# A change to a kernel

A Trainium2 kernel in raw Bass. Each change is traced through the code before it is run; then its result is given, and at the end why.

## The kernel

This version passes the check below. Parts that the changes do not touch are left out, as marked.

~~~python
import math
import concourse.bass as bass
from concourse import mybir
from contextlib import ExitStack
FP32 = mybir.dt.float32
BF16 = mybir.dt.bfloat16
I32 = mybir.dt.int32
ALU = mybir.AluOpType
ACT = mybir.ActivationFunctionType
AX = mybir.AxisListType
P = 128
class Signal:
    def __init__(self, sem, per_layer, before=0):
        self.sem, self.per_layer, self.before = sem, per_layer, before
    def at(self, layer, k):
        return layer * self.per_layer + (self.before + k)
class Chain:
    def __init__(self, eng, sem):
        self.eng, self.sem, self.n = eng, sem, 0
    def step(self, ins):
        ins.then_inc(self.sem, 1)
        self.n += 1
    def wait(self):
        self.eng.wait_ge(self.sem, self.n)
    def restart(self):
        if self.n:
            self.wait()
            self.eng.sem_clear(self.sem)
            self.n = 0
def slot_plan(n_nodes, n_edges, n_tiles):
    mean = (n_edges - n_nodes) / n_nodes
    tail, law, beyond = 1.0, math.exp(-mean), []
    for k in range(4 * int(mean) + 64):
        tail -= law
        beyond.append(n_nodes * max(tail, 0.0))
        law *= mean / (k + 1)
    plan = []
    for t in range(n_tiles):
        most = 0.05 if t == 0 else P * t
        plan.append(next(k for k, b in enumerate(beyond) if b <= most))
    return [max(k, 8) for k in plan[::-1]]
def build(nc, x, src, dst, w_p, b_p, w_q, w_h, w_u, w_mix, v_cols, out):
    N, D = x.shape
    L = w_mix.shape[0]
    E = src.shape[0]
    T = -(-N // P)
    NP = T * P
    LAST = N - (T - 1) * P
    PADS = NP - N
    EP, EC = 125, E // 125
    HC = 25
    HCH = EC // HC
    PLAN = slot_plan(N, E, T)
    KW = PLAN[T - 1]
    LENT = PLAN[0]
    PLAN[T - 1] = KW - LENT
    assert PADS and PLAN[T - 1] > 0
    STRIDE = 8
    WL = KW + STRIDE
    NW = -(-(E // STRIDE + 1) // 16) * 16
    RW = D + KW + 4
    NODE, DEG, ARCS, START = (KW + i for i in range(4))
    BATCHES = [(0, 7), (7, 13), (13, 19), (19, T)]
    SP_LEN = STRIDE * (NW - 1) + WL
    BINS = 64
    BB = BINS // 4
    GW = 4
    GROUPS = []
    for t in range(T):
        full, rest = divmod(PLAN[t], GW)
        k0 = 0
        sizes = [GW] + [rest] * (rest > 0) + [GW] * (full - 1)
        if t == T - 1:
            full, rest = divmod(PLAN[t] - 1, GW)
            sizes = [GW] + [rest] * (rest > 0) + [GW] * (full - 1) + [1]
        for j, nk in enumerate(sizes):
            GROUPS.append((t, j, k0, nk))
            k0 += nk
    NG = len(GROUPS)
    R = 16
    W = 2 * D + 1
    slot_before, slot_total = [], [0] * R
    for n, (_, _, _, nk) in enumerate(GROUPS):
        slot_total[n % R] += 16 * nk
        slot_before.append(slot_total[n % R])
    tile_groups = [[n for n, g in enumerate(GROUPS) if g[0] == t] for t in range(T)]
    END = {tile_groups[t][-1]: t for t in range(T)}
    CLOSE = {tile_groups[t][-1 - (t == T - 1)]: t for t in range(T)}
    CH = [(c, min(4, T - c)) for c in range(0, T, 4)]
    NC = len(CH)
    INV_N = 1.0 / N
    BN_EPS, LN_EPS, STD_EPS, SLOPE, DELTA = 1e-5, 1e-5, 1e-30, 0.01, 4.0
    ctx = ExitStack()
    with ctx:
        def sb(name, shape, dt=FP32):
            return ctx.enter_context(nc.sbuf_tensor(name, shape, dt))
        def sem(name):
            return ctx.enter_context(nc.semaphore(name))
        src_pad = nc.dram_tensor("src_pad", [SP_LEN], I32).ap()
        windows = nc.dram_tensor("windows", [NW, WL], I32).ap()
        rank_dram = nc.dram_tensor("rows_by_rank", [NP, RW], FP32).ap()
        p0_table = nc.dram_tensor("p_by_node", [NP, W], FP32).ap()
        p_table = nc.dram_tensor("p_by_rank", [NP, 2 * D], FP32).ap()
# ... lines 104 to 108 left out
        plan_sb = sb("plan_sb", [P, T])
# ... lines 110 to 126 left out
        arcs_nat = sb("arcs_nat", [P, T])
        index = sb("index", [P, T, KW + 4], I32)
        node_f = sb("node_f", [P, T])
        deg_r = sb("deg_r", [P, T])
        g_r = sb("g_r", [P, T])
        self_w = sb("self_w", [P, T])
        rdeg = sb("rdeg", [P, T])
        amp = sb("amp", [P, T])
        att = sb("att", [P, T])
        x_r = sb("x_r", [P, T, D])
        hT = sb("hT", [P, NP])
        uT = sb("uT", [P, NP])
        base = sb("base", [P, T, 5, D])
        TOP, SQR, LOW, S1, S2 = range(5)
        base_flat = base[:, :, :, :].rearrange("p t a d -> p (t a d)")
        G = sb("G", [P, R, GW, W])
        G_flat = G[:, :, :, :].rearrange("p r k f -> p (r k f)")
        def carver(flat, size):
            taken = [0]
            def carve(n):
                at = taken[0]
                taken[0] += n
                assert taken[0] <= size
                return flat[:, at:at + n]
            return carve
# ... lines 152 to 212 left out
        ps = ctx.enter_context(nc.psum_tensor("ps", [P, 8, 512], FP32))
        run = ps[:, 0:2, :].rearrange("p b (k f) -> p (b k) f", f=2 * D)
        low, top = (ps[:, b, :].rearrange("p (k d) -> p k d", d=D) for b in (3, 6))
        s_const = sem("constants_set")
        s_dst = sem("dst_loaded")
        s_plan = sem("plan_set")
        s_srcp = sem("src_padded")
        s_win = sem("windows_laid")
        s_digits = sem("digit_hots")
        s_hist = sem("digit_hots_used")
        s_cnt = sem("degrees_counted")
        s_deg = sem("degrees_copied")
        s_pre = sem("degree_prefixes")
# ... lines 226 to 234 left out
        s_infor = sem("indices_by_rank_loaded")
# ... lines 236 to 267 left out
        gathered = [Signal(sem(f"gathered{i}"), slot_total[i]) for i in range(R)]
        dve_used = Signal(sem("groups_compared"), NG)
        rank_kept = Signal(sem("ranks_kept"), NG)
# ... lines 271 to 307 left out
        p_copied = Signal(sem("p_squared"), NC, before=NC)
        p_stored = Signal(sem("p_stored"), 16 * NC)
# ... lines 310 to 318 left out
        def rows_out(c):
            return 16 * sum(CH[i][1] for i in range(c % 2, c + 1, 2))
        block = ctx.enter_context(nc.Block())
        def hot(t):
            return slice(t * P, (t + 1) * P)
        def cols(c):
            t0, nt = CH[c]
            return slice(t0 * P, (t0 + nt) * P)
        def over_bins(ap):
            return ap.rearrange("p (q f) -> p q f", q=4)
        @block.sync
        def _(sp):
            sp.dma_start(dst_i[:, :], dst.rearrange("(p c) -> p c", p=EP)).then_inc(s_dst, 16)
            sp.wait_ge(s_const, 1)
            sp.dma_start(src_pad[0:E].rearrange("(p c) -> p c", p=EP),
                         src.rearrange("(p c) -> p c", p=EP)).then_inc(s_srcp, 16)
            sp.dma_start(src_pad[E:SP_LEN].rearrange("(a c) -> a c", a=1), zeros_i[:, :]).then_inc(s_srcp, 16)
            sp.dma_start(w_p_sb[:, :], w_p[0]).then_inc(s_wc, 16)
            sp.dma_start(b_p_sb[:, :], b_p[0:1, :].to_broadcast([P, D])).then_inc(s_wc, 16)
            sp.wait_ge(s_srcp, 32)
            sp.dma_start(windows, bass.AP(tensor=src_pad.tensor, offset=0,
                                          ap=[[STRIDE, NW], [1, WL]])).then_inc(s_win, 16)
            sp.wait_ge(s_xpad, 1)
            sp.dma_start(rows[:, 0:T - 1, 0:D],
                         x[0:(T - 1) * P, :].rearrange("(t p) d -> p t d", p=P)).then_inc(s_xn, 16)
            sp.dma_start(rows[0:LAST, T - 1, 0:D], x[(T - 1) * P:N, :]).then_inc(s_xn, 16)
            sp.wait_ge(s_info, 1)
            for c, (t0, nt) in enumerate(CH):
                sp.wait_ge(s_p0, c + 1)
                sp.dma_start(p0_table[t0 * P:(t0 + nt) * P, :].rearrange("(t p) f -> p t f", p=P),
                             p_nat[:, t0:t0 + nt, :]).then_inc(s_pstored, 16)
            sp.wait_ge(s_rowd, 16 * T)
            by_rank = rank_dram[:, D:RW].bitcast(I32)
            sp.dma_start(index[:, 1:T, :], by_rank[P:NP, :].rearrange("(t p) f -> p t f", p=P)).then_inc(s_infor, 16)
            sp.dma_start(index[0:PADS, 0, 0:LENT], by_rank[NP - PADS:NP, KW - LENT:KW]).then_inc(s_infor, 16)
            sp.dma_start(index[0:PADS, 0, LENT:], by_rank[0:PADS, LENT:]).then_inc(s_infor, 16)
            sp.dma_start(index[PADS:P, 0, :], by_rank[PADS:P, :]).then_inc(s_infor, 16)
            sp.dma_start(x_r[:, :, :], rank_dram[:, 0:D].rearrange("(t p) d -> p t d", p=P)).then_inc(s_xr, 16)
            def of_layer(w, l):
                return w[l]
            def update_weights(l):
                sp.dma_start(w_u_sb[:, :, :], of_layer(w_u, l)).then_inc(s_wu, 16)
                sp.dma_start(w_q_sb[:, :], of_layer(w_q, l)).then_inc(s_wu, 16)
                sp.dma_start(w_h_sb[:, :], of_layer(w_h, l)).then_inc(s_wu, 16)
            def mix_weights(l):
                sp.dma_start(w_mix_sb[:, :], of_layer(w_mix, l)).then_inc(s_wa, 16)
                sp.dma_start(v_sb[:, :], of_layer(v_cols, l)).then_inc(s_wa, 16)
            update_weights(0)
            mix_weights(0)
            for l in range(L - 1):
                sp.wait_ge(p_added.sem, p_added.at(l, 0))
                sp.dma_start(w_p_sb[:, :], w_p[l + 1]).then_inc(s_wc, 16)
                sp.dma_start(b_p_sb[:, :], b_p[l + 1:l + 2, :].to_broadcast([P, D])).then_inc(s_wc, 16)
                sp.wait_ge(z_done.sem, z_done.at(l, T))
                update_weights(l + 1)
                for c, (t0, nt) in enumerate(CH):
                    sp.wait_ge(p_copied.sem, p_copied.at(l, c + 1))
                    sp.dma_start(p_table[t0 * P:(t0 + nt) * P, :].rearrange("(t p) f -> p t f", p=P),
                                 base[:, t0:t0 + nt, TOP:SQR + 1, :].rearrange("p t a d -> p t (a d)"))\
                        .then_inc(p_stored.sem, 16)
                sp.wait_ge(negpart.sem, negpart.at(l, NC))
                mix_weights(l + 1)
        @block.gpsimd
        def _(pool):
            g = nc.gpsimd
            g.memset(zeros_i[:, :], 0).then_inc(s_const, 1)
            g.memset(rows[:, T - 1, 0:D], 0.0).then_inc(s_xpad, 1)
            g.iota(digits[:, :, :], [[1, P], [0, HC]], base=0, channel_multiplier=0,
                   allow_small_or_imprecise_dtypes=True).then_inc(s_const, 1)
            g.memset(ones_b[:, :], 1.0)
            g.memset(ones_f[:, :], 1.0)
            g.memset(ones_d[:, :], 1.0 / D)
            g.memset(wide[:, :], 0.0)
            g.memset(centre[:, :], -1.0 / D)
            g.memset(eps_ln[:, :], LN_EPS)
            g.memset(eps_std[:, :], STD_EPS)
            g.memset(two_c[:, :], 2.0)
            g.memset(eps_bn[:, :], BN_EPS * N)
            g.memset(neg_one[:, :], -1.0)
            for t in range(T - 1):
                g.memset(plan_sb[:, t:t + 1], float(PLAN[t]))
            g.memset(plan_sb[:, T - 1:T], float(KW)).then_inc(s_plan, 1)
            pool.wait_ge(s_plan, 1)
            g.memset(plan_sb[0:PADS, 0:1], 1.0)
            g.memset(plan_sb[0:LAST, T - 1:T], float(PLAN[T - 1]))
            g.iota(slot_no[:, :, :], [[0, T], [1, KW]], base=0, channel_multiplier=0,
                   allow_small_or_imprecise_dtypes=True)
            g.iota(node_no[:, :], [[P, T]], base=0, channel_multiplier=1).then_inc(s_const, 1)
            pool.wait_ge(s_const, 3)
            g.affine_select(out=wide[:, :], in_=wide[:, :], compare_op=ALU.not_equal, fill=1.0,
# ... lines 409 to 413 left out
            g.affine_select(out=before_b[:, :], in_=ones_b[:, :], compare_op=ALU.is_gt, fill=0.0,
                            base=0, pattern=[[1, P]], channel_multiplier=-1).then_inc(s_const, 1)
            pool.wait_ge(s_win, 16)
            pool.wait_ge(s_row, 1)
# ... lines 418 to 452 left out
                                                         bass.IndirectOffsetOnAxis(ap=ex_rank[:, :], axis=0))\
                                        .then_inc(x_q, 16)
                        pool.nop()
                    pool.nop()
                pool.nop()
            def gather(l):
                for n, (t, _, k0, nk) in enumerate(GROUPS):
                    if n == R:
                        if l == 0:
                            pool.wait_ge(s_extra, 1)
                            pool.sem_inc(s_turn, 1)
                        extras(l)
                    if n >= R:
                        pool.wait_ge(dve_used.sem, dve_used.at(l, n - R + 1))
                        if l == 0:
                            pool.wait_ge(rank_kept.sem, rank_kept.at(l, n - R + 1))
                    for j in range(nk):
                        table, w = (p_table, 2 * D) if l else (p0_table, W)
                        g.indirect_dma_start(G[:, n % R, j, 0:w], None, table,
                                             bass.IndirectOffsetOnAxis(ap=index[:, t, k0 + j:k0 + j + 1], axis=0))\
                            .then_inc(gathered[n % R].sem, 16)
            pool.wait_ge(s_infor, 64)
            pool.wait_ge(s_pstored, 16 * NC)
            for l in range(L):
                if l:
                    pool.wait_ge(p_stored.sem, p_stored.at(l - 1, 16 * NC))
                gather(l)
            for t in range(T):
# ... lines 481 to 487 left out
        def _(pe):
            mm = nc.tensor.matmul
            cnt = ps[:, 0, 0:T]
            def count(b, first, last):
                for c in range(HC):
                    ins = mm(cnt, hot_lo[:, b, :, c], hot_hi[:, b, :, c],
                             start=first and c == 0, stop=last and c == HC - 1)
                return ins
            pe.wait_ge(s_digits, 1)
            count(0, True, False).then_inc(s_hist, 1)
            with pe.Fori(0, (HCH - 1) // 2 - 1) as i:
                pe.wait_ge(s_digits, 2 * i + 2)
# ... lines 500 to 504 left out
            pe.wait_ge(s_digits, HCH)
            count(0, False, True).then_inc(s_hist, 1)
            pe.wait_ge(s_const, 4)
            pe.wait_ge(s_deg, 1)
            mm(ps[:, 1, 0:T], before_f[:, :], deg[:, :], start=True, stop=True)
            mm(ps[:, 1, 32:32 + T], ones_f[:, :], deg[:, :], start=True, stop=True).then_inc(s_pre, 1)
            pe.wait_ge(s_bins, 1)
            hb = hot_bin[:, :, :].rearrange("p (q b) t -> p q (b t)", q=4)
# ... lines 513 to 544 left out
            def project(l, c):
                t0, nt = CH[c]
                if c == 0:
                    pe.wait_ge(s_wc, 32 * (l + 2))
                pe.wait_ge(h_ready.sem, h_ready.at(l, c + 1))
                if c >= 2:
                    pe.wait_ge(p_added.sem, p_added.at(l, c - 1))
                for i in range(nt):
                    ins = mm(ps[:, 4 + c % 2, i * D:(i + 1) * D], hT[:, hot(t0 + i)], w_p_sb[:, :],
                             start=True, stop=True)
                ins.then_inc(p_ps.sem, 1)
# ... lines 556 to 567 left out
            def own_weights(l):
                pe.wait_ge(w_summed.sem, w_summed.at(l, 1))
                mm(ps[:, 5, 0:3 * D], w_q_sb[:, :], w_sum[:, :], start=True, stop=True).then_inc(w_turned.sem, 1)
            def weight_sums(l):
                pe.wait_ge(s_wc, 32 * (l + 2))
                pe.wait_ge(w_ready.sem, w_ready.at(l, 1))
                mm(ps[:, 5, 0:D], ones_d[:, :], w_p_sb[:, :], start=True, stop=True).then_inc(p_shift.sem, 1)
# ... lines 575 to 587 left out
            def turn(l, t):
                pe.wait_ge(std_ready.sem, std_ready.at(l, t + 1))
                pe.wait_ge(low_ready.sem, low_ready.at(l, t + 1))
                if t >= 1:
                    pe.wait_ge(agg_copied.sem, agg_copied.at(l, t))
                for i in range(4):
                    ins = nc.tensor.transpose(ps[:, 2, i * D:(i + 1) * D],
                                              agg[:, t % 2, i * D:(i + 1) * D], ident[:, :])
                ins.then_inc(agg_turned.sem, 1)
# ... lines 597 to 609 left out
            def turn_update(l, t):
                pe.wait_ge(u_ready.sem, u_ready.at(l, t + 1))
                if t >= 1:
                    pe.wait_ge(u_copied.sem, u_copied.at(l, t))
                nc.tensor.transpose(ps[:, 7, 0:D], u_sb[:, t % 2, :], ident[:, :]).then_inc(u_turned.sem, 1)
            def stage_a(l):
                own_weights(l)
                for t in range(T):
                    if t == 0 and l < L - 1:
                        weight_sums(l)
                    turn(l, t)
                    update(l, t)
                    turn_update(l, t)
                    if t == 1:
                        lend(l)
            def mix(l, c):
                w = CH[c][1] * D
                if c >= 1:
                    pe.wait_ge(biased.sem, biased.at(l, c))
                mm(ps[:, 0, 0:w], w_mix_bn[:, :], uT[:, cols(c)], start=True, stop=True).then_inc(mixed.sem, 1)
            def variances(l, c):
                w = CH[c][1] * D
                pe.wait_ge(csq.sem, csq.at(l, c + 1))
                if c >= 1:
                    pe.wait_ge(ln_log.sem, ln_log.at(l, c))
                mm(ps[:, 1, 0:w], ones_d[:, :], cb[:, 1, c % 2, 0:w], start=True, stop=True).then_inc(var_ps.sem, 1)
            def centre_rows(l, c):
                w = CH[c][1] * D
                if c >= 2:
                    pe.wait_ge(normed.sem, normed.at(l, c - 1))
                mm(ps[:, 2 + c % 2, 0:w], centre[:, :], hT[:, cols(c)], start=True, stop=False)
                pe.wait_ge(leaked.sem, leaked.at(l, c + 1))
                mm(ps[:, 2 + c % 2, 0:w], centre[:, :], cb[:, 0, c % 2, 0:w], start=False,
                   stop=True).then_inc(centred.sem, 1)
            def add_input(l, c):
                t0, nt = CH[c]
                y = ps[:, 6 + c % 2, 0:nt * D]
                if c == 0:
                    pe.wait_ge(bias_ready.sem, bias_ready.at(l, 1))
                if c >= 2:
                    pe.wait_ge(f_done, CH[c - 1][0])
                mm(y, ident[:, :], x_r[:, t0:t0 + nt, :].rearrange("p t d -> p (t d)"), start=True, stop=False)
                pe.wait_ge(h_ready.sem, h_ready.at(l, c + 1))
                for i in range(nt):
                    ins = mm(y[:, i * D:(i + 1) * D], hT[:, hot(t0 + i)], ident[:, :], start=False, stop=i == nt - 1)
                ins.then_inc(f_turned, 1)
# ... lines 656 to 675 left out
        def _(act):
            f = nc.scalar.activation
            for s in range(NC + 1):
                if s < NC:
                    act.wait_ge(s_nT, s + 1)
                    f(uT[:, cols(s)], ps[:, s % 2, 0:CH[s][1] * D], ACT.Copy).then_inc(s_nh, 1)
                c = s - 1
                if c >= 0:
# ... lines 684 to 688 left out
            def project(l, c):
                t0, nt = CH[c]
                act.wait_ge(p_added.sem, p_added.at(l, c + 1))
                f(base[:, t0:t0 + nt, SQR, :], base[:, t0:t0 + nt, TOP, :], ACT.Square).then_inc(p_copied.sem, 1)
            for s in range(NC + 2):
                if s < NC:
                    act.wait_ge(s_xT, s + 1)
                    f(hT[:, cols(s)], ps[:, s % 2, 0:CH[s][1] * D], ACT.Copy).then_inc(h_ready.sem, 1)
                if s >= 2:
                    project(-1, s - 2)
# ... lines 699 to 701 left out
            def bases(l):
                act.wait_ge(p_copied.sem, p_copied.at(l, 0))
                for c, (t0, nt) in enumerate(CH):
                    if l:
                        f(hT[:, cols(c)], hT[:, cols(c)], ACT.Identity, bias=neg_one[:, 0:1])
                    f(base[:, t0:t0 + nt, LOW, :], base[:, t0:t0 + nt, TOP, :], ACT.Copy)
                    for t in range(t0, t0 + nt):
                        ins = f(base[:, t, S1:S2 + 1, :], base[:, t, TOP:SQR + 1, :], ACT.Copy,
                                scale=self_w[:, t:t + 1])
                    ins.then_inc(base_ready.sem, 1)
            def keep_ranks(l, n):
                t, _, k0, nk = GROUPS[n]
                act.wait_ge(gathered[n % R].sem, gathered[n % R].at(l, slot_before[n]))
                f(index[:, t, k0:k0 + nk], G[:, n % R, 0:nk, 2 * D], ACT.Copy).then_inc(rank_kept.sem, 1)
            def begin(l, t):
                n = tile_groups[t][0]
                act.wait_ge(gathered[n % R].sem, gathered[n % R].at(l, slot_before[n]))
                if t:
                    act.wait_ge(low_ready.sem, low_ready.at(l, t))
                f(run, G[:, n % R, :, 0:2 * D], ACT.Copy)
                f(top, G[:, n % R, :, 0:D], ACT.Copy)
                f(low, G[:, n % R, :, 0:D], ACT.Copy).then_inc(begun.sem, 1)
            def square_mean(l, t):
                act.wait_ge(summed.sem, summed.at(l, t + 1))
                if t >= 2:
                    act.wait_ge(var_ready.sem, var_ready.at(l, t - 1))
                f(msq[:, t % 2, :], tot[:, t % 2, 0:D], ACT.Square, scale=rdeg[:, t:t + 1]).then_inc(mean_sq.sem, 1)
                if t == 0:
                    f(base[0:PADS, 0, S1:S2 + 1, :], tot[0:PADS, 0, :].rearrange("p (a d) -> p a d", d=D),
                      ACT.Copy).then_inc(lent_sums.sem, 1)
            def deviation(l, t):
                act.wait_ge(var_ready.sem, var_ready.at(l, t + 1))
                f(agg[:, t % 2, 2 * D:3 * D], agg[:, t % 2, 3 * D:4 * D], ACT.Sqrt,
                  bias=eps_std[:, 0:1]).then_inc(std_ready.sem, 1)
            def copy_turned(l, t):
                act.wait_ge(agg_turned.sem, agg_turned.at(l, t + 1))
                if t >= 2:
                    act.wait_ge(z_done.sem, z_done.at(l, t - 1))
                f(aggT[:, t % 2, :], ps[:, 2, :], ACT.Copy).then_inc(agg_copied.sem, 1)
            def copy_product(l, t):
                act.wait_ge(z_done.sem, z_done.at(l, t + 1))
                if t >= 2:
                    act.wait_ge(u_turned.sem, u_turned.at(l, t - 1))
                f(u_sb[:, t % 2, :], ps[:, 4, 0:D], ACT.Copy).then_inc(z_copied.sem, 1)
            def copy_update(l, t):
                if t == 0:
                    act.wait_ge(s_wa, 32 * (l + 1))
                act.wait_ge(u_turned.sem, u_turned.at(l, t + 1))
                f(uT[:, hot(t)], ps[:, 7, 0:D], ACT.Identity, bias=v_sb[:, 5:6]).then_inc(u_copied.sem, 1)
# ... lines 751 to 765 left out
            def add_bias(l, c):
                w = CH[c][1] * D
                act.wait_ge(mixed.sem, mixed.at(l, c + 1))
                if c >= 2:
                    act.wait_ge(centred.sem, centred.at(l, c - 1))
                f(cb[:, 0, c % 2, 0:w], ps[:, 0, 0:w], ACT.Identity, bias=mix_bias[:, 0:1]).then_inc(biased.sem, 1)
            def square_centred(l, c):
                w = CH[c][1] * D
                act.wait_ge(centred.sem, centred.at(l, c + 1))
                if c >= 2:
                    act.wait_ge(normed.sem, normed.at(l, c - 1))
                f(cb[:, 1, c % 2, 0:w], ps[:, 2 + c % 2, 0:w], ACT.Square).then_inc(csq.sem, 1)
            def inverse_deviation(l, c):
                w = CH[c][1] * D
                act.wait_ge(var_ps.sem, var_ps.at(l, c + 1))
                f(cb[:, 1, c % 2, 0:w], ps[:, 1, 0:w], ACT.Ln, bias=eps_ln[:, 0:1]).then_inc(ln_log.sem, 1)
                act.wait_ge(ln_log.sem, ln_log.at(l, c + 1))
                f(cb[:, 1, c % 2, 0:w], cb[:, 1, c % 2, 0:w], ACT.Exp, scale=-0.5).then_inc(ln_sd.sem, 1)
            def exponential(l, c):
                w = CH[c][1] * D
                act.wait_ge(negpart.sem, negpart.at(l, c + 1))
                f(cb[:, 2, c % 2, 0:w], cb[:, 2, c % 2, 0:w], ACT.Exp).then_inc(expd.sem, 1)
            def final_deviation(c):
                nt = CH[c][1]
                act.wait_ge(f_var, c + 1)
                f(fsd[:, 0, c % 2, 0:nt], fmv[:, c % 2, 0:nt, 1], ACT.Ln, bias=eps_ln[:, 0:1]).then_inc(f_log, 1)
                act.wait_ge(f_log, c + 1)
                f(fsd[:, 0, c % 2, 0:nt], fsd[:, 0, c % 2, 0:nt], ACT.Exp, scale=-0.5).then_inc(f_sd, 1)
            def final_norm(c):
                act.wait_ge(f_shift, c + 1)
                if c >= 2:
                    act.wait_ge(f_out[c % 2], rows_out(c - 2))
                for i in range(CH[c][1]):
                    f(o_sb[:, c % 2, i * D:(i + 1) * D], ps[:, 6 + c % 2, i * D:(i + 1) * D], ACT.Identity,
                      scale=fsd[:, 0, c % 2, i:i + 1], bias=fsd[:, 1, c % 2, i:i + 1]).then_inc(f_done, 1)
# ... lines 801 to 826 left out
        def _(dve):
            v = nc.vector
            ch = Chain(dve, s_dch)
            TT, TS, STT = v.tensor_tensor, v.tensor_scalar, v.scalar_tensor_tensor
# ... lines 831 to 838 left out
            def hots(b, at):
                lo = digit_b[:, 0:1, bass.ds(at, HC)]
                hi = digit_b[:, 1:2, bass.ds(at, HC)]
                TT(hot_lo[:, b, :, :], digits[0:EP, :, :], lo.to_broadcast([EP, P, HC]), ALU.is_equal)
                TT(hot_hi[:, b, :, :], digits[0:EP, 0:T, :], hi.to_broadcast([EP, T, HC]),
                   ALU.is_equal).then_inc(s_digits, 1)
# ... lines 845 to 899 left out
            def win(i, t0, t1, w, o=0):
                return win_f[:, i, :].rearrange("p (t k) -> p t k", k=WL)[:, t0:t1, o:o + w]
            def per_node(ap, t0, t1, w):
                return ap[:, t0:t1].rearrange("p (t a) -> p t a", a=1).to_broadcast([P, t1 - t0, w])
            ch.step(TS(small[:, 1, :], deg[:, :], -1.0, None, ALU.add))
            for b, (t0, t1) in enumerate(BATCHES):
# ... lines 906 to 937 left out
                dve.sem_inc(s_ready, 1)
            dve.wait_ge(s_infor, 64)
            v.tensor_copy(node_f[:, :], index[:, :, NODE])
            v.tensor_copy(start_r[:, :], index[:, :, START])
            v.tensor_copy(g_r[:, :], index[:, :, ARCS])
            v.tensor_copy(deg_r[:, :], index[:, :, DEG]).then_inc(s_rows, 1)
            dve.wait_ge(s_rows, 1)
            ch.step(TS(small[:, 0, :], deg_r[:, :], 1.0, None, ALU.add))
            ch.wait()
            ch.step(v.reciprocal(rdeg[:, :], small[:, 0, :]))
            ch.step(TT(small[:, 4, :], plan_sb[:, :], g_r[:, :], ALU.max))
            ch.wait()
            ch.step(TT(self_w[:, :], small[:, 0, :], small[:, 4, :], ALU.subtract))
            TT(small[:, 3, :], g_r[:, :], plan_sb[:, :], ALU.subtract).then_inc(s_idx, 1)
            dve.wait_ge(s_gT, 1)
            v.tensor_reduce(extra_t[:, :], ps[0:T, 4, 0:P], AX.X, ALU.max).then_inc(s_most, 1)
            dve.wait_ge(s_mostT, 1)
            ch.step(v.memset(small[0:1, 1, :], 1.0))
            ch.step(v.tensor_copy(extra_f[:, 0:T], ps[0:1, 5, 0:T]))
            ch.wait()
# ... lines 958 to 967 left out
            def project(l, c):
                t0, nt = CH[c]
                if c == 0:
                    dve.wait_ge(s_wc, 32 * (l + 2))
                dve.wait_ge(p_ps.sem, p_ps.at(l, c + 1))
                TT(base[:, t0:t0 + nt, TOP, :], ps[:, 4 + c % 2, 0:nt * D].rearrange("p (t d) -> p t d", d=D),
                   (b_p_low if l >= 0 else b_p_sb)[:, :].rearrange("p (t d) -> p t d", t=1).to_broadcast([P, nt, D]),
                   ALU.add).then_inc(p_added.sem, 1)
# ... lines 976 to 980 left out
            ch.step(v.reciprocal(att[:, :], amp[:, :]))
            ch.restart()
            def accumulate(l, n):
                t, j, _, nk = GROUPS[n]
                if j == 0:
                    return
                dve.wait_ge(gathered[n % R].sem, gathered[n % R].at(l, slot_before[n]))
                if n not in CLOSE and n in END:
                    sums, most, least = tot[:, t % 2, :], agg[:, t % 2, 0:D], agg[:, t % 2, D:2 * D]
                    TT(sums, sums, G[:, n % R, 0, 0:2 * D], ALU.add).then_inc(summed.sem, 1)
                    TT(most, most, G[:, n % R, 0, 0:D], ALU.max).then_inc(dve_used.sem, 1)
                    TT(least, least, G[:, n % R, 0, 0:D], ALU.min).then_inc(low_ready.sem, 1)
                    return
                if j == 1:
                    dve.wait_ge(begun.sem, begun.at(l, t + 1))
                else:
                    dve.wait_ge(dve_used.sem, dve_used.at(l, n))
                here = G[:, n % R, 0:nk, 0:D]
                TT(run[:, 0:nk, :], run[:, 0:nk, :], G[:, n % R, 0:nk, 0:2 * D], ALU.add)
                TT(top[:, 0:nk, :], top[:, 0:nk, :], here, ALU.max)
                TT(low[:, 0:nk, :], low[:, 0:nk, :], here, ALU.min).then_inc(dve_used.sem, 2 if j == 1 else 1)
                if j == 1:
                    own_rows(l, n)
            def own_rows(l, n):
                t = GROUPS[n][0]
                if t % 4 == 0:
                    dve.wait_ge(base_ready.sem, base_ready.at(l, t // 4 + 1))
                dve.wait_ge(dve_used.sem, dve_used.at(l, n + 1))
                ch.step(TT(run[:, 0, :], run[:, 0, :], base[:, t, S1:S2 + 1, :].rearrange("p a d -> p (a d)"), ALU.add))
                if t:
                    ch.step(TT(top[:, 0, :], top[:, 0, :], base[:, t, TOP, :], ALU.max))
                    ch.step(TT(low[:, 0, :], low[:, 0, :], base[:, t, LOW, :], ALU.min))
                ch.wait()
            def borrow(l):
                dve.wait_ge(base_ready.sem, base_ready.at(l, NC))
                dve.wait_ge(lent_moved.sem, lent_moved.at(l, 1))
                rows = base[:, T - 1, S1:S2 + 1, :].rearrange("p a d -> p (a d)")
                ch.step(TT(rows, rows, ps[:, 5, 0:2 * D], ALU.add))
                for i, own, op in ((2, TOP, ALU.max), (3, LOW, ALU.min)):
                    rows = base[:, T - 1, own, :]
                    ch.step(TT(rows, rows, ps[:, 5, i * D:(i + 1) * D], op))
                ch.wait()
            def own_weights(l):
                dve.wait_ge(s_wu, 48 * (l + 1))
                TT(w_sum[:, :], w_u_sb[:, 0, :], w_u_sb[:, 1, :], ALU.add).then_inc(w_summed.sem, 1)
                dve.wait_ge(w_turned.sem, w_turned.at(l, 1))
                v.tensor_copy(w_own[:, D:3 * D], ps[:, 5, D:3 * D])
                TT(w_own[:, 0:D], ps[:, 5, 0:D], w_h_sb[:, :], ALU.add).then_inc(w_ready.sem, 1)
            def extras(l):
                xc = Chain(dve, s_xch)
                valid, pos, new = ex_f[:, 0:1], ex_f[:, 1:2], ex_f[:, 2:3]
                def of_tile(ap, t):
                    return ap[:, bass.ds(t, 1)]
                def of_base(i, k, t):
                    return base[:, bass.ds(t, 1), i:i + k, :].rearrange("p a k d -> p (a k d)")
                got, used = ex_row[:, 0:2 * D], ex_p[:, 0:2 * D]
                total = dve.value_load(extra_i[0:1, T:T + 1], min_val=0, max_val=T * E)
                with dve.If(total > 0):
                    dve.wait_ge(base_ready.sem, base_ready.at(l, NC))
                    with dve.Fori(0, T) as t:
                        more = dve.value_load(extra_i[0:1, bass.ds(t, 1)], min_val=0, max_val=T * E)
                        ahead = dve.value_load(extra_i[0:1, bass.ds(t + (T + 1), 1)], min_val=0, max_val=T * E)
                        done = dve.snap(l * total + ahead) if l else ahead
                        done_by_rank = dve.snap((l - 1) * total + ahead) if l > 1 else ahead
                        xc.step(v.tensor_copy(ex_k[:, :], of_tile(plan_sb, t)))
                        xc.restart()
# ... lines 1047 to 1095 left out
            def lend(l):
                most, least = agg[:, 0, 0:D], agg[:, 0, D:2 * D]
                v.tensor_copy(base[0:PADS, 0, TOP, :], most[0:PADS, :])
                v.tensor_copy(base[0:PADS, 0, LOW, :], least[0:PADS, :]).then_inc(lent_extremes.sem, 1)
                dve.wait_ge(lent_extremes.sem, lent_extremes.at(l, 1))
                TT(most, most, base[:, 0, TOP, :], ALU.max)
                TT(least, least, base[:, 0, LOW, :], ALU.min).then_inc(low_ready.sem, 1)
            def variance(l, t):
                dve.wait_ge(mean_sq.sem, mean_sq.at(l, t + 1))
                ch.step(STT(var[:, t % 2, :], tot[:, t % 2, D:2 * D], rdeg[:, t:t + 1], msq[:, t % 2, :],
                            ALU.mult, ALU.subtract))
                ch.wait()
                TS(agg[:, t % 2, 3 * D:4 * D], var[:, t % 2, :], 0.0, None, ALU.max).then_inc(var_ready.sem, 1)
            def combine(l, t):
                U, z = u_sb[:, t % 2, :], ps[:, 4, :]
                dve.wait_ge(z_copied.sem, z_copied.at(l, t + 1))
                ch.step(STT(U, z[:, D:2 * D], amp[:, t:t + 1], U, ALU.mult, ALU.add))
                ch.wait()
                STT(U, z[:, 2 * D:3 * D], att[:, t:t + 1], U, ALU.mult, ALU.add).then_inc(u_ready.sem, 1)
            def statistics(l, t):
                dve.wait_ge(u_copied.sem, u_copied.at(l, t + 1))
                n = PADS if t == 0 else 0
                ch.step(v.bn_stats(bstats[:, t, :], uT[:, t * P + n:(t + 1) * P]))
# ... lines 1119 to 1154 left out
            def leak(l, c):
                t_c = cb[:, 0, c % 2, 0:CH[c][1] * D]
                dve.wait_ge(biased.sem, biased.at(l, c + 1))
                STT(t_c, t_c, SLOPE, t_c, ALU.mult, ALU.max).then_inc(leaked.sem, 1)
            def norm(l, c):
                w = CH[c][1] * D
                dve.wait_ge(ln_sd.sem, ln_sd.at(l, c + 1))
                STT(hT[:, cols(c)], ps[:, 2 + c % 2, 0:w], v_sb[:, 3:4], cb[:, 1, c % 2, 0:w],
                    ALU.mult, ALU.mult).then_inc(normed.sem, 1)
                dve.wait_ge(normed.sem, normed.at(l, c + 1))
                TS(cb[:, 2, c % 2, 0:w], hT[:, cols(c)], v_sb[:, 4:5], 0.0, ALU.add, ALU.min)\
                    .then_inc(negpart.sem, 1)
            def elu_plus_one(l, c):
                w = CH[c][1] * D
                dve.wait_ge(expd.sem, expd.at(l, c + 1))
                STT(hT[:, cols(c)], hT[:, cols(c)], beta_up[:, 0:1], cb[:, 2, c % 2, 0:w], ALU.add, ALU.max)\
                    .then_inc(h_ready.sem, 1)
            def final_statistics(c):
                nt = CH[c][1]
                dve.wait_ge(f_turned, c + 1)
                for i in range(nt):
                    ch.step(v.bn_stats(fstats[:, i, :], ps[:, 6 + c % 2, i * D:(i + 1) * D]))
                ch.wait()
                for i in range(nt):
                    ch.step(v.bn_aggr(fmv[:, c % 2, i, :], fstats[:, i, :]))
                ch.wait()
                dve.sem_inc(f_var, 1)
            def final_shift(c):
                nt = CH[c][1]
                dve.wait_ge(f_sd, c + 1)
                STT(fsd[:, 1, c % 2, 0:nt], fmv[:, c % 2, 0:nt, 0], -1.0, fsd[:, 0, c % 2, 0:nt],
                    ALU.mult, ALU.mult).then_inc(f_shift, 1)
# ... lines 1187 to 1204 left out
def kernel(x, src, dst, L0_gnn_Mw, L0_gnn_Mb, L0_gnn_Uw, L0_gnn_Ub, L0_gnn_bn_g, L0_gnn_bn_b,
# ... lines 1206 to 1210 left out
    L, D = Mw.shape[0], Mw.shape[1]
# ... lines 1212 to 1220 left out
    args = [nc.dram_tensor(f"in_{k}", a.shape, mybir.dt.from_np(a.dtype), kind="ExternalInput").ap()
            for k, a in arrays.items()]
    out = nc.dram_tensor("out_h", arrays["x"].shape, FP32, kind="ExternalOutput").ap()
# ... lines 1224 to 1227 left out
~~~

## The check

Each version is built for the chip and then run in the instruction-level simulator with its race detector on. The run must end, and the outputs must be finite and agree with the reference within bounds. A version can fail by a data race, a semaphore race, a deadlock, NaN or inf, wrong values, a read of memory that it has not written, or a refusal by the build. The simulator fills memory that was never written with NaN and refuses most reads of bytes that still belong to an earlier tile.

## Change 1, to the kernel above

~~~diff
--- before.py
+++ after.py
@@ -38,7 +38,11 @@
     for t in range(n_tiles):
         most = 0.05 if t == 0 else P * t
         plan.append(next(k for k, b in enumerate(beyond) if b <= most))
-    return [max(k, 8) for k in plan[::-1]]
+    return [max(k, 8) for k in plan[::-1]], beyond
+def ranks_over(beyond, n_nodes, k):
+    if k >= len(beyond):
+        return 0
+    return math.ceil(beyond[k] + 2 * math.sqrt(beyond[k] * (1 - beyond[k] / n_nodes)))
 def build(nc, x, src, dst, w_p, b_p, w_q, w_h, w_u, w_mix, v_cols, out):
     N, D = x.shape
     L = w_mix.shape[0]
@@ -50,11 +54,50 @@
     EP, EC = 125, E // 125
     HC = 25
     HCH = EC // HC
-    PLAN = slot_plan(N, E, T)
+    PLAN, BEYOND = slot_plan(N, E, T)
     KW = PLAN[T - 1]
     LENT = PLAN[0]
     PLAN[T - 1] = KW - LENT
     assert PADS and PLAN[T - 1] > 0
+    FEW = P - 16
+    SHARED = {}
+    for t in range(2, T - 1):
+        m = ranks_over(BEYOND, N, PLAN[t] - 1) - P * (T - 1 - t)
+        if 0 < m < FEW:
+            SHARED[t] = [[(P - m, P, PLAN[t] - 1)]]
+    OWN_K = PLAN[T - 1]
+    while OWN_K > 1:
+        a = min(PADS, max(1, ranks_over(BEYOND, N, OWN_K - 1 + LENT)))
+        b = min(LAST, max(0, ranks_over(BEYOND, N, OWN_K - 1) - PADS))
+        if a + b >= FEW:
+            break
+        OWN_K -= 1
+    assert OWN_K < PLAN[T - 1]
+    SHARED[T - 1] = []
+    for q in range(OWN_K, PLAN[T - 1]):
+        a = min(PADS, max(1, ranks_over(BEYOND, N, q + LENT)))
+        b = min(LAST, max(0, ranks_over(BEYOND, N, q) - PADS))
+        SHARED[T - 1].append(([(LAST - b, LAST, q)] if b else []) + [(P - a, P, q + LENT)])
+    PARTS, filled = [], 0
+    for t, slots in SHARED.items():
+        for s, ranges in enumerate(slots):
+            for lo, hi, q in ranges:
+                while lo < hi:
+                    c, o = divmod(filled, P)
+                    w = min(hi - lo, P - o)
+                    PARTS.append((t, s, lo, lo + w, q, c, o))
+                    filled += w
+                    lo += w
+    NOV = -(-filled // P)
+    OWN = {}
+    for t, slots in SHARED.items():
+        for s, ranges in enumerate(slots):
+            at, OWN[t, s] = 0, []
+            for lo, hi, _ in ranges:
+                if lo > at:
+                    OWN[t, s].append((at, lo))
+                at = hi
+    NL = T - 1 + len(SHARED[T - 1])
     STRIDE = 8
     WL = KW + STRIDE
     NW = -(-(E // STRIDE + 1) // 16) * 16
@@ -65,7 +108,7 @@
     BINS = 64
     BB = BINS // 4
     GW = 4
-    GROUPS = []
+    GROUPS, own_slots, shared_slots = [], [], []
     for t in range(T):
         full, rest = divmod(PLAN[t], GW)
         k0 = 0
@@ -73,21 +116,30 @@
         if t == T - 1:
             full, rest = divmod(PLAN[t] - 1, GW)
             sizes = [GW] + [rest] * (rest > 0) + [GW] * (full - 1) + [1]
+        left, s0 = len(SHARED.get(t, ())), 0
         for j, nk in enumerate(sizes):
+            sh = 0 if t < T - 1 and j == 0 else min(left, nk)
+            own_slots.append(nk - sh)
+            shared_slots.append(range(s0, s0 + sh))
             GROUPS.append((t, j, k0, nk))
-            k0 += nk
+            k0 += nk - sh
+            s0 += sh
+            left -= sh
+        assert left == 0
     NG = len(GROUPS)
-    R = 16
+    R = 14
     W = 2 * D + 1
     slot_before, slot_total = [], [0] * R
-    for n, (_, _, _, nk) in enumerate(GROUPS):
-        slot_total[n % R] += 16 * nk
+    kept_to = [sum(k > 0 for k in own_slots[:n + 1]) for n in range(NG)]
+    for n in range(NG):
+        slot_total[n % R] += 16 * own_slots[n]
         slot_before.append(slot_total[n % R])
     tile_groups = [[n for n, g in enumerate(GROUPS) if g[0] == t] for t in range(T)]
     END = {tile_groups[t][-1]: t for t in range(T)}
     CLOSE = {tile_groups[t][-1 - (t == T - 1)]: t for t in range(T)}
     CH = [(c, min(4, T - c)) for c in range(0, T, 4)]
     NC = len(CH)
+    chunk_of = [c for c, (_, nt) in enumerate(CH) for _ in range(nt)]
     INV_N = 1.0 / N
     BN_EPS, LN_EPS, STD_EPS, SLOPE, DELTA = 1e-5, 1e-5, 1e-30, 0.01, 4.0
     ctx = ExitStack()
@@ -130,6 +182,11 @@
         deg_r = sb("deg_r", [P, T])
         g_r = sb("g_r", [P, T])
         self_w = sb("self_w", [P, T])
+        limits = sb("limits", [P, 3, NL])
+        bare = sb("bare", [P, T])
+        part_no = sb("part_no", [P, 1])
+        shared_index = sb("shared_index", [P, NOV, 2], I32)
+        shared = sb("shared_rows", [P, NOV, W])
         rdeg = sb("rdeg", [P, T])
         amp = sb("amp", [P, T])
         att = sb("att", [P, T])
@@ -216,6 +273,15 @@
         s_const = sem("constants_set")
         s_dst = sem("dst_loaded")
         s_plan = sem("plan_set")
+        s_cleared = sem("shared_index_cleared")
+        s_sidx = sem("shared_index_loaded")
+        s_skept = sem("shared_ranks_kept")
+        s_firstp = sem("first_p_stored_by_rank")
+        shared_in = Signal(sem("shared_rows_gathered"), 16 * NOV)
+        def transfers(n):
+            t = GROUPS[n][0]
+            return 16 * sum(len(OWN[t, s]) + sum(p[:2] == (t, s) for p in PARTS) for s in shared_slots[n])
+        brought = {n: Signal(sem(f"shared_slots{n}_brought"), transfers(n)) for n in range(NG) if shared_slots[n]}
         s_srcp = sem("src_padded")
         s_win = sem("windows_laid")
         s_digits = sem("digit_hots")
@@ -350,7 +416,7 @@
             sp.wait_ge(s_rowd, 16 * T)
             by_rank = rank_dram[:, D:RW].bitcast(I32)
             sp.dma_start(index[:, 1:T, :], by_rank[P:NP, :].rearrange("(t p) f -> p t f", p=P)).then_inc(s_infor, 16)
-            sp.dma_start(index[0:PADS, 0, 0:LENT], by_rank[NP - PADS:NP, KW - LENT:KW]).then_inc(s_infor, 16)
+            sp.dma_start(index[0:PADS, 0, 0:LENT], by_rank[NP - PADS:NP, OWN_K:OWN_K + LENT]).then_inc(s_infor, 16)
             sp.dma_start(index[0:PADS, 0, LENT:], by_rank[0:PADS, LENT:]).then_inc(s_infor, 16)
             sp.dma_start(index[PADS:P, 0, :], by_rank[PADS:P, :]).then_inc(s_infor, 16)
             sp.dma_start(x_r[:, :, :], rank_dram[:, 0:D].rearrange("(t p) d -> p t d", p=P)).then_inc(s_xr, 16)
@@ -365,10 +431,40 @@
                 sp.dma_start(v_sb[:, :], of_layer(v_cols, l)).then_inc(s_wa, 16)
             update_weights(0)
             mix_weights(0)
+            sp.wait_ge(s_cleared, 1)
+            for t, _, lo, hi, q, c, o in PARTS:
+                sp.dma_start(shared_index[o:o + hi - lo, c, :], by_rank[t * P + lo:t * P + hi, q:q + 2])\
+                    .then_inc(s_sidx, 16)
+            for t in SHARED:
+                sp.wait_ge(p_copied.sem, p_copied.at(-1, chunk_of[t] + 1))
+                sp.dma_start(p_table[t * P:(t + 1) * P, :],
+                             base[:, t, TOP:SQR + 1, :].rearrange("p a d -> p (a d)")).then_inc(s_firstp, 16)
+            def shared_rows(l):
+                sp.wait_ge(shared_in.sem, shared_in.at(l, 16 * NOV))
+                if l == 0:
+                    sp.wait_ge(s_firstp, 16 * len(SHARED))
+                else:
+                    sp.wait_ge(p_stored.sem, p_stored.at(l - 1, 16 * NC))
+                for n, (t, _, _, _) in enumerate(GROUPS):
+                    if not shared_slots[n]:
+                        continue
+                    if n >= R:
+                        sp.wait_ge(dve_used.sem, dve_used.at(l, n - R + 1))
+                        if l == 0:
+                            sp.wait_ge(rank_kept.sem, rank_kept.at(l, kept_to[n - R]))
+                    for i, s in enumerate(shared_slots[n]):
+                        at = own_slots[n] + i
+                        for lo, hi in OWN[t, s]:
+                            sp.dma_start(G[lo:hi, n % R, at, 0:2 * D], p_table[t * P + lo:t * P + hi, :])\
+                                .then_inc(brought[n].sem, 16)
+                        for _, _, lo, hi, _, c, o in (p for p in PARTS if p[:2] == (t, s)):
+                            sp.dma_start(G[lo:hi, n % R, at, 0:2 * D], shared[o:o + hi - lo, c, 0:2 * D])\
+                                .then_inc(brought[n].sem, 16)
             for l in range(L - 1):
                 sp.wait_ge(p_added.sem, p_added.at(l, 0))
                 sp.dma_start(w_p_sb[:, :], w_p[l + 1]).then_inc(s_wc, 16)
                 sp.dma_start(b_p_sb[:, :], b_p[l + 1:l + 2, :].to_broadcast([P, D])).then_inc(s_wc, 16)
+                shared_rows(l)
                 sp.wait_ge(z_done.sem, z_done.at(l, T))
                 update_weights(l + 1)
                 for c, (t0, nt) in enumerate(CH):
@@ -378,6 +474,7 @@
                         .then_inc(p_stored.sem, 16)
                 sp.wait_ge(negpart.sem, negpart.at(l, NC))
                 mix_weights(l + 1)
+            shared_rows(L - 1)
         @block.gpsimd
         def _(pool):
             g = nc.gpsimd
@@ -395,10 +492,21 @@
             g.memset(two_c[:, :], 2.0)
             g.memset(eps_bn[:, :], BN_EPS * N)
             g.memset(neg_one[:, :], -1.0)
+            g.memset(shared_index[:, :, :], 0).then_inc(s_cleared, 1)
+            g.iota(part_no[:, :], [[0, 1]], base=0, channel_multiplier=1, allow_small_or_imprecise_dtypes=True)
+            g.memset(limits[:, 0, :], 0.0)
+            g.memset(limits[:, 1:3, :], float(P))
             for t in range(T - 1):
                 g.memset(plan_sb[:, t:t + 1], float(PLAN[t]))
             g.memset(plan_sb[:, T - 1:T], float(KW)).then_inc(s_plan, 1)
             pool.wait_ge(s_plan, 1)
+            for t, slots in SHARED.items():
+                for s, ranges in enumerate(slots):
+                    col = t + s
+                    g.memset(limits[:, 0, col:col + 1], float(ranges[-1][0]))
+                    for lo, hi, _ in ranges[:-1]:
+                        g.memset(limits[:, 1, col:col + 1], float(lo))
+                        g.memset(limits[:, 2, col:col + 1], float(hi))
             g.memset(plan_sb[0:PADS, 0:1], 1.0)
             g.memset(plan_sb[0:LAST, T - 1:T], float(PLAN[T - 1]))
             g.iota(slot_no[:, :, :], [[0, T], [1, KW]], base=0, channel_multiplier=0,
@@ -456,7 +564,17 @@
                     pool.nop()
                 pool.nop()
             def gather(l):
-                for n, (t, _, k0, nk) in enumerate(GROUPS):
+                for n, (t, _, k0, _) in enumerate(GROUPS):
+                    table, w = (p_table, 2 * D) if l else (p0_table, W)
+                    if n == tile_groups[2][0]:
+                        if l == 0:
+                            pool.wait_ge(s_sidx, 16 * len(PARTS))
+                        if l == 1:
+                            pool.wait_ge(s_skept, 1)
+                        for c in range(NOV):
+                            g.indirect_dma_start(shared[:, c, 0:w], None, table,
+                                                 bass.IndirectOffsetOnAxis(ap=shared_index[:, c, 0:1], axis=0))\
+                                .then_inc(shared_in.sem, 16)
                     if n == R:
                         if l == 0:
                             pool.wait_ge(s_extra, 1)
@@ -465,9 +583,8 @@
                     if n >= R:
                         pool.wait_ge(dve_used.sem, dve_used.at(l, n - R + 1))
                         if l == 0:
-                            pool.wait_ge(rank_kept.sem, rank_kept.at(l, n - R + 1))
-                    for j in range(nk):
-                        table, w = (p_table, 2 * D) if l else (p0_table, W)
+                            pool.wait_ge(rank_kept.sem, rank_kept.at(l, kept_to[n - R]))
+                    for j in range(own_slots[n]):
                         g.indirect_dma_start(G[:, n % R, j, 0:w], None, table,
                                              bass.IndirectOffsetOnAxis(ap=index[:, t, k0 + j:k0 + j + 1], axis=0))\
                             .then_inc(gathered[n % R].sem, 16)
@@ -710,12 +827,20 @@
                                 scale=self_w[:, t:t + 1])
                     ins.then_inc(base_ready.sem, 1)
             def keep_ranks(l, n):
-                t, _, k0, nk = GROUPS[n]
+                t, _, k0, _ = GROUPS[n]
+                nk = own_slots[n]
+                if n == tile_groups[2][0]:
+                    act.wait_ge(shared_in.sem, shared_in.at(l, 16 * NOV))
+                    f(shared_index[:, :, 0], shared[:, :, 2 * D], ACT.Copy).then_inc(s_skept, 1)
+                if nk == 0:
+                    return
                 act.wait_ge(gathered[n % R].sem, gathered[n % R].at(l, slot_before[n]))
                 f(index[:, t, k0:k0 + nk], G[:, n % R, 0:nk, 2 * D], ACT.Copy).then_inc(rank_kept.sem, 1)
             def begin(l, t):
                 n = tile_groups[t][0]
                 act.wait_ge(gathered[n % R].sem, gathered[n % R].at(l, slot_before[n]))
+                if n in brought:
+                    act.wait_ge(brought[n].sem, brought[n].at(l, transfers(n)))
                 if t:
                     act.wait_ge(low_ready.sem, low_ready.at(l, t))
                 f(run, G[:, n % R, :, 0:2 * D], ACT.Copy)
@@ -941,6 +1066,19 @@
             v.tensor_copy(start_r[:, :], index[:, :, START])
             v.tensor_copy(g_r[:, :], index[:, :, ARCS])
             v.tensor_copy(deg_r[:, :], index[:, :, DEG]).then_inc(s_rows, 1)
+            ch.step(TT(limits[:, :, :], part_no[:, :].rearrange("p (a b) -> p a b", a=1).to_broadcast([P, 3, NL]),
+                       limits[:, :, :], ALU.is_ge))
+            ch.wait()
+            ch.step(TT(limits[:, 0, :], limits[:, 0, :], limits[:, 1, :], ALU.add))
+            ch.wait()
+            ch.step(TT(limits[:, 0, :], limits[:, 0, :], limits[:, 2, :], ALU.subtract))
+            ch.wait()
+            ch.step(TS(limits[:, 1, :], limits[:, 0, :], -1.0, 1.0, ALU.mult, ALU.add))
+            ch.wait()
+            ch.step(v.tensor_copy(bare[:, 0:T - 1], limits[:, 1, 0:T - 1]))
+            ch.step(v.tensor_reduce(bare[:, T - 1:T], limits[:, 1, T - 1:NL], AX.X, ALU.add))
+            ch.wait()
+            ch.step(TT(plan_sb[:, :], plan_sb[:, :], bare[:, :], ALU.subtract))
             dve.wait_ge(s_rows, 1)
             ch.step(TS(small[:, 0, :], deg_r[:, :], 1.0, None, ALU.add))
             ch.wait()
@@ -948,6 +1086,8 @@
             ch.step(TT(small[:, 4, :], plan_sb[:, :], g_r[:, :], ALU.max))
             ch.wait()
             ch.step(TT(self_w[:, :], small[:, 0, :], small[:, 4, :], ALU.subtract))
+            ch.wait()
+            ch.step(TT(self_w[:, :], self_w[:, :], bare[:, :], ALU.subtract))
             TT(small[:, 3, :], g_r[:, :], plan_sb[:, :], ALU.subtract).then_inc(s_idx, 1)
             dve.wait_ge(s_gT, 1)
             v.tensor_reduce(extra_t[:, :], ps[0:T, 4, 0:P], AX.X, ALU.max).then_inc(s_most, 1)
@@ -985,6 +1125,8 @@
                 if j == 0:
                     return
                 dve.wait_ge(gathered[n % R].sem, gathered[n % R].at(l, slot_before[n]))
+                if n in brought:
+                    dve.wait_ge(brought[n].sem, brought[n].at(l, transfers(n)))
                 if n not in CLOSE and n in END:
                     sums, most, least = tot[:, t % 2, :], agg[:, t % 2, 0:D], agg[:, t % 2, D:2 * D]
                     TT(sums, sums, G[:, n % R, 0, 0:2 * D], ALU.add).then_inc(summed.sem, 1)
@@ -1014,6 +1156,8 @@
             def borrow(l):
                 dve.wait_ge(base_ready.sem, base_ready.at(l, NC))
                 dve.wait_ge(lent_moved.sem, lent_moved.at(l, 1))
+                if l == 0:
+                    dve.wait_ge(s_firstp, 16 * len(SHARED))
                 rows = base[:, T - 1, S1:S2 + 1, :].rearrange("p a d -> p (a d)")
                 ch.step(TT(rows, rows, ps[:, 5, 0:2 * D], ALU.add))
                 for i, own, op in ((2, TOP, ALU.max), (3, LOW, ALU.min)):
@@ -1037,6 +1181,8 @@
                 total = dve.value_load(extra_i[0:1, T:T + 1], min_val=0, max_val=T * E)
                 with dve.If(total > 0):
                     dve.wait_ge(base_ready.sem, base_ready.at(l, NC))
+                    if l == 0:
+                        dve.wait_ge(s_firstp, 16 * len(SHARED))
                     with dve.Fori(0, T) as t:
                         more = dve.value_load(extra_i[0:1, bass.ds(t, 1)], min_val=0, max_val=T * E)
                         ahead = dve.value_load(extra_i[0:1, bass.ds(t + (T + 1), 1)], min_val=0, max_val=T * E)
~~~

### Trace

1. The diff, hunk by hunk.
- `slot_plan` also returns `beyond`; `ranks_over` is new.
- New tables `SHARED`, `OWN_K`, `PARTS`, `NOV`, `OWN`, `NL`.
- Groups gain `own_slots` and `shared_slots`; `R` goes from 16 to 14; `kept_to` and `chunk_of` are new.
- SBUF: `limits`, `bare`, `part_no`, `shared_index`, `shared`; `G` shrinks.
- Semaphores: `s_cleared`, `s_sidx`, `s_skept`, `s_firstp`, `shared_in`, `brought[n]`.
- SP: the lent index columns move to `OWN_K`; it loads `shared_index`, stores the first p into `p_table`, and runs `shared_rows(l)`.
- Pool: memsets, iota, gathers into `shared`, fewer gathers per group.
- ACT: `keep_ranks` and `begin`.
- DVE: `limits` arithmetic, `plan_sb`, `self_w`, and waits in `accumulate`, `borrow`, `extras`.

2. Slot arithmetic. Is every arc still covered exactly once? For t in 2..T-2 the shared slot is `PLAN[t] - 1`, and the index cursor advances by `nk - sh`. With PLAN 9 the sizes are [4, 1, 4]: j=0 has own 0..3, j=1 has own 0 and shared 1, j=2 has own 4..7. Columns 0..7 are own and column 8 is shared. On tile T-1 the own columns are 0..OWN_K-1. Lent rows now read `OWN_K:OWN_K + LENT`, and shared slot q takes `q + LENT` for the top ranks and q for the others. The top ranks cover 0..KW-1 without a gap.

3. Do partitions outside a shared range get correct weights? They receive their own row through `OWN[t, s]`. `limits` row 0 holds the last lo; rows 1 and 2 hold lo and hi of the first range, else P. The result is (p>=lo2) + (p>=lo1) - (p>=hi1), which is 1 inside a range, also when `P - a == LAST`. Default columns 0, P, P give 1, so `bare` is 0. `plan_sb` drops by `bare`; rows summed are max(plan', g) + bare, and `self_w` subtracts both. More arcs than plan' go to extras starting at plan'. On T-1 a and b do not grow with q, so each partition's shared slots form a prefix and plan' is the right start. The extras body is partly left out.

4. Columns of `limits`: `col = t + s`, largest T-1+len-1 = NL-1. The full memsets precede the memset that raises `s_plan`, and the pool waits on it before overwriting columns. The column writes precede the `node_no` iota, which raises `s_const`; DVE reads them only after `s_infor` 64, which follows the rank rows. Each dependent DVE step has `ch.wait()` between, as the Trainium skill's VectorE page requires, since the drain does not protect a same-engine read after write. The last `plan_sb` step is covered by the `ch.wait()` after `small[:, 0, :]`.

5. `self_w` is rewritten after a `ch.wait()`. ACT reads it in `bases`. The write is followed in the queue by `small[:, 3, :]` with `s_idx`, and the chain is waited on again before the projection work. Closed.

6. `shared_index`: memset, `s_cleared`, then the SP loads; the pool waits `16 * len(PARTS)` before gathering. Unfilled partitions of the last column hold 0, a legal row, so `shared` has no unwritten rows. Columns `q:q + 2` reach at most KW+1, inside KW+4.

7. Can ACT's write of ranks collide with the gather that reads the indices? `shared_in.at(l, 16 * NOV)` is the full total, so all gathers have landed. Layer 1 gathers wait `s_skept` 1. Those gathers write `0:2 * D`, while ACT read column 2D. Nothing is left here.

8. Does the layer l+1 gather into `shared` overrun SP's transfers out of it? SP's copies raise `brought[n]`; DVE or ACT waits for the full `transfers(n)`; projection and `p_stored` for layer l follow, and the pool waits `p_stored.at(l, 16 * NC)`. The chain is complete.

9. G slots on SP. For n >= 14, `dve_used.at(l, n - 13)` is waited on. If group n-14 is a j=0 group, the count jumps by 2 at j=1, which itself waits `begun`, so ACT's read is finished. `kept_to[n - R]` counts only groups with own slots, matching the early return in `keep_ranks`. For n < 14 in layer 0, SP first waits `shared_in`, behind the pool's `s_infor` and `s_pstored` waits, so setup scratch carved from G is as finished as for the pool. In later layers `p_stored` covers all consumers. Pool and SP write different slot positions of the same group.

10. The very last group raises `dve_used` on its middle instruction while the third still reads G. Group NG-1 is reused only in the next layer, after `p_stored`, so the early increment does no harm.

11. Groups with zero own slots: `gathered` gets no increment, `slot_before[n]` keeps its earlier value, and that wait is met by earlier gathers. `begin` on T-1 may have all four slots shared; `brought` orders it. `begin` reads all GW slots, and own plus shared is 4.

12. First p store: `p_copied.at(-1, c + 1)` = -NC + NC + c + 1 = c + 1. It reads `base` TOP and SQR. Who overwrites those in layer 0? `borrow` writes T-1 and now waits `s_firstp`; extras wait too; `lend` touches tile 0, not in SHARED; `bases` writes LOW, S1, S2. The next projection follows `brought`, behind SP's own `s_firstp` wait. Layer 0's `p_stored` overwrites `p_table` only after the `brought` consumers finish.

13. Deadlock? `shared_rows(0)` comes after w_p/b_p for layer 1 and after `update_weights(0)`, `mix_weights(0)`. It needs the pool's shared gathers, which need `s_sidx`, issued earlier on SP. The `p_copied(-1)` waits need `x_r` and the first weights, issued before. While SP walks the groups nothing in the layer's aggregation waits on a later SP load; `update_weights(l + 1)` serves only layer l+1. The gathers for `shared` sit before tile 2's first group, and `keep_ranks` waits there in the same order. No cycle appears. The pool's extras now run at n == 14; where DVE calls its extras is left out.

14. Each `brought[n]`, `shared_in`, `s_sidx` and `s_firstp` wait asks for a full total, so no partial DMA count can satisfy it, which is the rule the Trainium skill's DMA page gives. The next layer's increments start after this layer's waits.

15. Operands: the SBUF to SBUF and DRAM to SBUF copies into G are fp32 both sides, with partitions in dim 0. The ACT rank copy repeats the shape and cast of `index`. DVE broadcasts are [P, 3, NL]. G gives back 2·4·257·4 = 8224 bytes per partition; `shared` costs 1028·NOV. N and E are not printed, so neither the space total nor the carver's limit on the smaller G can be formed.

16. Weighing: no printed line fails. The riskiest access is SP's write into a G slot beside the pool's; it is closed by `sp.wait_ge(dve_used.sem, dve_used.at(l, n - R + 1))` before it and by the `brought[n]` waits after it. The residual risk is the unseen carve size and the extras position under R = 14. The forecast is a pass.

Verdict before the run: it passes the check (chance of passing: 77 in 100).

### Result

The version passed the check. It also gave the right result on a Trainium2 chip.

## Why change 1 passed

A near version deadlocked:

~~~text
DeadlockException: Deadlock detected!
simulate(): machine quiescent with 8 timeline(s) still parked — deadlock:
  Core 0: PE waits for SP, SP waits for DVE, DVE waits for PE.
  The program has branches, so an instruction said to be still to come may never run.
  Core 0: PE is stuck at I-5227 (EventSemaphore, just before kernel.py:694): p_weights_loaded (Sem149) is 32 and must be >= 64. SP I-225 (DMACopy, kernel.py:469) would add 16, but comes 61 instructions after I-154, where SP is stuck; 3 more instructions would add to it.
[cut]
~~~

From that version to this one (the hunks that bear on the fault; 7 others are left out):

~~~diff
--- before.py
+++ after.py
@@ -465,8 +462,8 @@
                                 .then_inc(brought[n].sem, 16)
             for l in range(L - 1):
-                shared_rows(l)
                 sp.wait_ge(p_added.sem, p_added.at(l, 0))
                 sp.dma_start(w_p_sb[:, :], w_p[l + 1]).then_inc(s_wc, 16)
                 sp.dma_start(b_p_sb[:, :], b_p[l + 1:l + 2, :].to_broadcast([P, D])).then_inc(s_wc, 16)
+                shared_rows(l)
                 sp.wait_ge(z_done.sem, z_done.at(l, T))
                 update_weights(l + 1)
~~~

The easiest thing to break was where SP's long `shared_rows(l)` walk sits in its queue. In `stage_a`, at `t == 0`, PE runs `weight_sums(l)` before `turn(l, 0)`. Its first line is `pe.wait_ge(s_wc, 32 * (l + 2))`, which is 64 at layer 0. The setup loads of `w_p_sb` and `b_p_sb` give 32, and the other 32 come from the two loads for `l + 1`. In this version those loads stand before `shared_rows(l)`.

The near version called `shared_rows(l)` first. Its message shows `p_weights_loaded` at 32, needing 64, with SP's I-225 coming 61 instructions after I-154, where SP is stuck. The cycle is PE on SP, SP on DVE, DVE on PE. The SP wait is likely `dve_used` inside `shared_rows(0)`: DVE can presumably free no more G slots until PE gets past `weight_sums(0)`, though the order of DVE's calls is left out. The DVE wait is not named. "3 more instructions would add to it" fits two loads in each of two passes of `range(L - 1)`.

The rule comes from the code and the message: a queue stopped at a wait issues nothing behind it. The 7 other hunks are not printed and are marked as not bearing on the fault.

The trace in hindsight. The forecast was right. Step 13 decided it: `shared_rows(0)` "comes after w_p/b_p for layer 1", and nothing during the walk needs a later SP load. It reached the right order but never quoted `weight_sums` or its 64, the wait that makes the order necessary, and it named the G slot write as the riskiest place instead. Rechecked: sizes [4, 1, 4] for PLAN 9, `p_copied.at(-1, c + 1)` = c + 1, and 8224 bytes at W = 257. Steps 3 and 13 leaned on the left-out extras code, and step 15 could not form the space total. The pass settles the carve size, the fit in SBUF and the extras position under R = 14 for the tested inputs.

To carry over. When a long series of waits on consumers is added to a DMA-issuing queue, list the loads queued behind it and find the first wait on each. If an engine those consumers depend on needs such a load before the series can finish, it must not stand behind the series in that queue.
